# A change to a kernel

A Trainium2 kernel in raw Bass for eight cores. Each change is traced through the code before it is run; then its result is given, and at the end why.

## The inputs

From the reference program:

~~~python
kernel_name = 'mk_recurrent_d1_jaxref_4096_8803b8'
def setup_inputs(seed: int = 0):
    np.random.seed(seed)
    _w = jnp.asarray
    def _L0_attn_setup():
        import jax, jax.numpy as jnp
        import numpy as np
        EMBED = 4096
        H = 32
        KV = 8
        D = EMBED // H
        REP = H // KV
        def _rope(t, cos, sin):
            t = t.reshape(*t.shape[:-1], 2, D // 2)
            t1, t2 = (t[..., 0, :], t[..., 1, :])
            return jnp.concatenate([t1 * cos - t2 * sin, t1 * sin + t2 * cos], axis=-1)
        key = jax.random.key(seed)
        ks = jax.random.split(key, 7)
        B, S = (1, 2048)
        x = jax.random.normal(ks[0], (B, S, EMBED), dtype=jnp.float32)
        wq = jax.random.normal(ks[1], (EMBED, EMBED), dtype=jnp.float32) * 0.02
        bq = jax.random.normal(ks[2], (EMBED,), dtype=jnp.float32) * 0.02
        wk = jax.random.normal(ks[3], (EMBED, KV * D), dtype=jnp.float32) * 0.02
        bk = jax.random.normal(ks[4], (KV * D,), dtype=jnp.float32) * 0.02
        wv = jax.random.normal(ks[5], (EMBED, KV * D), dtype=jnp.float32) * 0.02
        bv = jax.random.normal(ks[6], (KV * D,), dtype=jnp.float32) * 0.02
        return {'x': x, 'wq': wq, 'bq': bq, 'wk': wk, 'bk': bk, 'wv': wv, 'bv': bv}
    _L0_attn_in = _L0_attn_setup()
    def _L0_ffn_setup():
        import jax, jax.numpy as jnp
        import numpy as np
        def sparsemax(z):
            E = z.shape[-1]
            z_sorted = -jnp.sort(-z, axis=-1)
            z_cum = jnp.cumsum(z_sorted, axis=-1)
            k = jnp.arange(1, E + 1, dtype=z.dtype)
            support = 1.0 + k * z_sorted > z_cum
            k_z = jnp.sum(support, axis=-1, keepdims=True)
            tau_sum = jnp.take_along_axis(z_cum, k_z.astype(jnp.int32) - 1, axis=-1)
            tau = (tau_sum - 1.0) / k_z.astype(z.dtype)
            return jnp.maximum(z - tau, 0.0)
        key = jax.random.key(seed)
        ks = jax.random.split(key, 6)
        B, S, D_IN, D_OUT, E, R = (8, 2048, 4096, 4096, 8, 16)
        x = jax.random.normal(ks[0], (B, S, D_IN), dtype=jnp.float32)
        W_base = jax.random.normal(ks[1], (D_OUT, D_IN), dtype=jnp.float32) * D_IN ** (-0.5)
        b_base = jax.random.normal(ks[2], (D_OUT,), dtype=jnp.float32) * 0.01
        W_router = jax.random.normal(ks[3], (E, D_IN), dtype=jnp.float32) * D_IN ** (-0.5)
        b_router = jnp.zeros((E,), dtype=jnp.float32)
        lora_A = jax.random.normal(ks[4], (E, D_IN, R), dtype=jnp.float32) * D_IN ** (-0.5)
        lora_B = jnp.zeros((E, R, D_OUT), dtype=jnp.float32)
        return {'x': x, 'W_base': W_base, 'b_base': b_base, 'W_router': W_router, 'b_router': b_router, 'lora_A': lora_A, 'lora_B': lora_B}
    _L0_ffn_in = _L0_ffn_setup()
    _d = {
        "L0_attn_x": _L0_attn_in["x"],
        "L0_attn_wq": _L0_attn_in["wq"],
        "L0_attn_bq": _L0_attn_in["bq"],
        "L0_attn_wk": _L0_attn_in["wk"],
        "L0_attn_bk": _L0_attn_in["bk"],
        "L0_attn_wv": _L0_attn_in["wv"],
        "L0_attn_bv": _L0_attn_in["bv"],
        "L0_ffn_W_base": _L0_ffn_in["W_base"],
        "L0_ffn_b_base": _L0_ffn_in["b_base"],
        "L0_ffn_W_router": _L0_ffn_in["W_router"],
        "L0_ffn_b_router": _L0_ffn_in["b_router"],
        "L0_ffn_lora_A": _L0_ffn_in["lora_A"],
        "L0_ffn_lora_B": _L0_ffn_in["lora_B"],
    }
    _x0 = _d["L0_attn_x"]
    _d["L0_attn_x"] = jax.random.normal(jax.random.fold_in(jax.random.key(seed), 1), (4, 2048, 4096), dtype=_x0.dtype)
    del _x0
    return _d
~~~

## The kernel

This version passes the check below.

~~~python
import numpy as np
from contextlib import ExitStack
import concourse.bass as bass
import concourse.mybir as mybir
from concourse.bass_utils import run_bass_kernel_spmd
F32 = mybir.dt.float32
BF16 = mybir.dt.bfloat16
AF = mybir.ActivationFunctionType
ALU = mybir.AluOpType
AX = mybir.AxisListType.X
DM = 4096
SEQ = 2048
NH = 16
NKV = 4
NT = 16
RSC = 0.08838834764831843
GUARD = (1.02 * RSC) ** 2
PRO = 64
FILLS = [("K", 0, b) for b in range(4)] + [("Q", 0, b) for b in range(4)]
for _h in range(NH):
    FILLS += [("G", _h, b) for b in range(4)]
    if _h % 4 == 1 and _h // 4 < 3:
        FILLS += [("K", _h // 4 + 1, b) for b in range(4)]
    if _h < NH - 1:
        FILLS += [("Q", _h + 1, b) for b in range(4)]
NMM = {"K": 32, "Q": 32, "G": 33}
COST = {"K": 1, "Q": 1, "G": 1}
def plan():
    steps = [[] for _ in range(PRO + 64 * NH)]
    done = [0] * len(FILLS)
    def spread(which, at):
        total = sum(NMM[FILLS[f][0]] * COST[FILLS[f][0]] for f in which)
        spent, k, j = 0, 0, 0
        for i, st in enumerate(at):
            while k < len(which) and spent * len(at) < total * (i + 1):
                f = which[k]
                kind = FILLS[f][0]
                need = (total * (i + 1) - spent * len(at) + COST[kind] * len(at) - 1) // (COST[kind] * len(at))
                n = min(NMM[kind] - j, max(1, need))
                steps[st].append((f, j, j + n))
                spent += n * COST[kind]
                j += n
                if j == NMM[kind]:
                    done[f] = st
                    k, j = k + 1, 0
    spread(list(range(8)), list(range(PRO)))
    f0 = 8
    for h in range(NH):
        n = 4 + (4 if h % 4 == 1 and h // 4 < 3 else 0) + (4 if h < NH - 1 else 0)
        base = PRO + 64 * h
        if h < NH - 1:
            spread(list(range(f0, f0 + n)), list(range(base, base + 64)))
        else:
            for b in range(4):
                spread([f0 + b], list(range(base + (0, 10, 24, 38)[b], base + (10, 24, 38, 52)[b])))
        f0 += n
    return steps, done
STEPS, DONE = plan()
ROPES = [f for f in range(len(FILLS)) if FILLS[f][0] != "G"]
GATES = [f for f in range(len(FILLS)) if FILLS[f][0] == "G"]
ROPE_OF = {f: i for i, f in enumerate(ROPES)}
GATE_OF = {(FILLS[f][1], FILLS[f][2]): i for i, f in enumerate(GATES)}
ROPE_Q = {(FILLS[f][1], FILLS[f][2]): i for i, f in enumerate(ROPES) if FILLS[f][0] == "Q"}
def at_step(fills, later, first=0):
    out = {}
    for i, f in enumerate(fills):
        out.setdefault(DONE[f] + later + (first if DONE[f] < PRO else 0), []).append(i)
    return out
ROPE_EV, ROPE_DO, ROPE_SQ = at_step(ROPES, 1), at_step(ROPES, 2), at_step(ROPES, 5)
ROPE_PT, ROPE_NM, ROPE_MX = at_step(ROPES, 6), at_step(ROPES, 8, 4), at_step(ROPES, 9, 4)
GATE_U, GATE_T, GATE_Y = at_step(GATES, 1), at_step(GATES, 3), at_step(GATES, 4)
LAST = PRO + 64 * NH + 10
BLOCKS = [FILLS[f][:2] for f in range(0, len(FILLS), 4)]
NB = len(BLOCKS)
BLOCK_AT = {}
for _w in range(2, NB):
    BLOCK_AT.setdefault(DONE[4 * (_w - 2) + 3] + 1, []).append(_w)
def av_steps(n):
    i = n % 16
    if n == 64 * NH:
        return [n - 3, n - 2, n - 1]
    if i == 0:
        return [n - 3, n - 2, n - 1] if n else []
    return [n - 3] if i >= 3 else []
def build_nc():
    nc = bass.Bass("TRN2", target_bir_lowering=False)
    xb = nc.dram_tensor("xb", [SEQ, DM], F32, kind="ExternalInput").ap()
    xr = nc.dram_tensor("xr", [64, 128, 512], F32, kind="ExternalInput").ap()
    wvp = nc.dram_tensor("wvp", [128, 32 * 512], F32, kind="ExternalInput").ap()
    law = nc.dram_tensor("law", [128, 32 * 136], F32, kind="ExternalInput").ap()
    wblk = nc.dram_tensor("wblk", [NB, 128, 33 * 128], F32, kind="ExternalInput").ap()
    bq2 = nc.dram_tensor("bq2", [128, NH], F32, kind="ExternalInput").ap()
    bk2 = nc.dram_tensor("bk2", [128, NKV], F32, kind="ExternalInput").ap()
    bb2 = nc.dram_tensor("bb2", [128, NH], F32, kind="ExternalInput").ap()
    bvr = nc.dram_tensor("bvr", [1, 512], F32, kind="ExternalInput").ap()
    brr = nc.dram_tensor("brr", [1, 8], F32, kind="ExternalInput").ap()
    cosf = nc.dram_tensor("cosf", [128, SEQ], F32, kind="ExternalInput").ap()
    ssin = nc.dram_tensor("ssin", [128, SEQ], F32, kind="ExternalInput").ap()
    i128 = nc.dram_tensor("i128", [128, 128], F32, kind="ExternalInput").ap()
    m32 = nc.dram_tensor("m32", [128, 128], F32, kind="ExternalInput").ap()
    out = nc.dram_tensor("out", [64, 128, 512], F32, kind="ExternalOutput").ap()
    es = ExitStack()
    SB = lambda n, sh, d: es.enter_context(nc.sbuf_tensor(n, sh, d))
    with es:
        xnt = SB("xnt", [128, 4 * 32 * 512], BF16)
        vt = SB("vt", [128, 16 * 4 * 130], BF16)
        ar = SB("ar", [128, 32000], BF16)
        c_id = SB("c_id", [128, 128], BF16)
        c_m32 = SB("c_m32", [128, 128], BF16)
        c_bq = SB("c_bq", [128, NH], F32)
        c_bk = SB("c_bk", [128, NKV], F32)
        c_bb = SB("c_bb", [128, NH], F32)
        c_br = SB("c_br", [128, 8], F32)
        c_eps = SB("c_eps", [128, 1], F32)
        c_scr = SB("c_scr", [128, 1], F32)
        kmx = SB("kmx", [128, 4], F32)
        part = SB("part", [128, 32], BF16)
        nmx = SB("nmx", [128, 2], F32)
        kmax2 = SB("kmax2", [128, 2], F32)
        qmx = SB("qmx", [128, 8], F32)
        bnd2 = SB("bnd2", [128, 8], F32)
        c_half = SB("c_half", [128, 1], F32)
        root = SB("root", [128, 8], F32)
        cneg = SB("cneg", [128, 8], F32)
        rz = SB("rz", [128, 4], F32)
        bank = [es.enter_context(nc.psum_tensor(f"pb{i}", [128, 512], F32)) for i in range(8)]
        xn4 = xnt[:].rearrange("p (tb fc c) -> p tb fc c", tb=4, c=512)
        vt4 = vt[:].rearrange("p (t k c) -> p t k c", t=16, c=130)
        def b16(o, n):
            return ar[:, o // 2:o // 2 + n]
        def f32(o, n):
            return ar[:, o // 2:o // 2 + 2 * n].bitcast(F32)
        wslot = [b16(0, 4224), b16(8448, 4224)]
        c_cos, c_sin = b16(16896, 2048), b16(20992, 2048)
        qch = [b16(25088 + 1024 * i, 512) for i in range(5)]
        qraw, qsw = b16(30208, 512), b16(31232, 512)
        exps = [b16(32256 + 1024 * i, 512) for i in range(4)]
        ych = [b16(36352 + 1024 * i, 512) for i in range(4)]
        turned, wide, wideT = b16(44544, 512), f32(45568, 32), f32(45696, 32)
        ubuf, tbuf, prod = f32(40448, 512), f32(42496, 512), f32(44544, 512)
        xo = [f32(46592, 512), f32(48640, 512)]
        yfeat = b16(50688, 512)
        hwT = b16(51712, 2048)
        kt = [b16(55808, 2048), b16(59904, 2048)]
        wv4 = b16(0, 16384).rearrange("p (k fc c) -> p k fc c", k=4, c=128)
        xs = [b16(32768, 4096), b16(40960, 4096), b16(51712, 4096)]
        bvrow = f32(49152, 512)
        law3 = b16(32768, 4352).rearrange("p (fc c) -> p fc c", c=136)
        bst = f32(60416, 48)
        mv = f32(60608, 2)
        sdv, rsd, nmr = f32(60616, 1), f32(60620, 1), f32(60624, 1)
        htok = b16(59904, 2048)
        zl, rv, mf = f32(41984, 128), f32(42496, 128), f32(43008, 128)
        tau, sr, cnt, rc = f32(43520, 16), f32(43584, 16), f32(43648, 16), f32(43712, 16)
        z3, rv3, mf3 = (a.rearrange("p (t c) -> p t c", c=8) for a in (zl, rv, mf))
        sem = lambda n: es.enter_context(nc.semaphore(n))
        s_cst, s_id, s_m32, s_law, s_cs = sem("s_cst"), sem("s_id"), sem("s_m32"), sem("s_law"), sem("s_cs")
        s_x = [sem("s_x0"), sem("s_x1"), sem("s_x2")]
        s_wv = [sem(f"s_wv{i}") for i in range(4)]
        s_w = [sem("s_w0"), sem("s_w1")]
        s_xl = [sem("s_xl0"), sem("s_xl1")]
        s_out = [sem("s_out0"), sem("s_out1")]
        s_yt = sem("s_yt")
        s_tr, s_v, s_lg, s_fill, s_s, s_av = sem("s_tr"), sem("s_v"), sem("s_lg"), sem("s_fill"), sem("s_s"), sem("s_av")
        s_prt = sem("s_prt")
        s_nrm, s_htr = sem("s_nrm"), sem("s_htr")
        s_fev = [sem("s_fev0"), sem("s_fev1")]
        s_sd, s_tev, s_exp, s_sq, s_t, s_hwT = sem("s_sd"), sem("s_tev"), sem("s_exp"), sem("s_sq"), sem("s_t"), sem("s_hwT")
        s_ini, s_var, s_xn, s_vadd, s_lev, s_hw = sem("s_ini"), sem("s_var"), sem("s_xn"), sem("s_vadd"), sem("s_lev"), sem("s_hw")
        s_rope, s_nmax, s_bq, s_y, s_avf, s_res = sem("s_rope"), sem("s_nmax"), sem("s_bq"), sem("s_y"), sem("s_avf"), sem("s_res")
        s_root, s_bnd = sem("s_root"), sem("s_bnd")
        block = es.enter_context(nc.Block())
        @block.gpsimd
        def _(e):
            def x_load(t):
                e.dma_start(out=xs[t % 3], in_=xb[128 * t:128 * t + 128, :]).then_inc(s_x[t % 3], 16)
            def wv_load(k):
                e.dma_start(out=wv4[:, k, :, :].rearrange("p fc c -> p (fc c)"),
                            in_=wvp[:, 4096 * k:4096 * k + 4096]).then_inc(s_wv[k], 16)
            x_load(0)
            e.dma_start(out=c_id[:], in_=i128).then_inc(s_id, 16)
            e.dma_start(out=c_m32[:], in_=m32).then_inc(s_m32, 16)
            x_load(1)
            wv_load(0)
            x_load(2)
            wv_load(1)
            for t in range(3, NT):
                e.wait_ge(s_tr, 4 * (t - 2))
                x_load(t)
                if t < 5:
                    wv_load(t - 1)
            e.wait_ge(s_tr, 4 * NT)
            e.dma_start(out=law3.rearrange("p fc c -> p (fc c)"), in_=law).then_inc(s_law, 16)
            e.wait_ge(s_v, NT)
            e.dma_start(out=wslot[0], in_=wblk[0]).then_inc(s_w[0], 16)
            e.dma_start(out=c_cos, in_=cosf).then_inc(s_cs, 16)
            e.dma_start(out=c_sin, in_=ssin).then_inc(s_cs, 16)
            e.dma_start(out=wslot[1], in_=wblk[1]).then_inc(s_w[1], 16)
            for st in range(LAST):
                for r in ROPE_MX.get(st, ()):
                    kind, h, b = FILLS[ROPES[r]]
                    if kind == "Q":
                        u = 4 * h + b
                        e.wait_ge(s_bq, u + 1)
                        e.tensor_tensor(root[:, u % 8:u % 8 + 1], bnd2[:, u % 8:u % 8 + 1], c_half[:],
                                        ALU.pow).then_inc(s_root, 1)
                        e.wait_ge(s_root, u + 1)
                        e.tensor_scalar(cneg[:, u % 8:u % 8 + 1], root[:, u % 8:u % 8 + 1], -1.0, None,
                                        ALU.mult).then_inc(s_bnd, 1)
                for w in BLOCK_AT.get(st, ()):
                    e.wait_ge(s_fill, 4 * (w - 2) + 4)
                    e.dma_start(out=wslot[w % 2], in_=wblk[w]).then_inc(s_w[w % 2], 16)
        @block.sync
        def _(e):
            e.dma_start(out=c_bq[:], in_=bq2).then_inc(s_cst, 16)
            e.dma_start(out=c_bk[:], in_=bk2).then_inc(s_cst, 16)
            e.dma_start(out=c_bb[:], in_=bb2).then_inc(s_cst, 16)
            e.dma_start(out=c_br[:], in_=brr.partition_broadcast(128)).then_inc(s_cst, 16)
            e.dma_start(out=bvrow, in_=bvr.partition_broadcast(128)).then_inc(s_cst, 16)
            e.wait_ge(s_vadd, NT)
            for u in range(2):
                e.dma_start(out=xo[u], in_=xr[u]).then_inc(s_xl[u], 16)
            for st in range(LAST):
                n = st - PRO
                for g in GATE_Y.get(st, ()):
                    e.wait_ge(s_y, g + 1)
                    if g >= 1:
                        e.wait_ge(s_yt, 16 * g)
                    if g >= 4:
                        e.wait_ge(s_avf, g - 3)
                    e.dma_start_transpose(out=ych[g % 4].rearrange("p (t c) -> p t c", c=128), in_=yfeat).then_inc(s_yt, 16)
                if n % 16 == 1 and 1 < n <= 64 * NH + 1:
                    u = n // 16 - 1
                    e.wait_ge(s_res, u + 1)
                    e.dma_start(out=out[u], in_=xo[u % 2]).then_inc(s_out[u % 2], 16)
                    if u + 2 < 64:
                        e.wait_ge(s_out[u % 2], 16 * (u // 2 + 1))
                        e.dma_start(out=xo[u % 2], in_=xr[u + 2]).then_inc(s_xl[u % 2], 16)
            e.wait_ge(s_out[0], 16 * 32)
            e.wait_ge(s_out[1], 16 * 32)
        @block.vector
        def _(e):
            e.memset(vt4[:, :, :, 128:130], 2.0)
            e.memset(c_half[:], 0.5)
            e.memset(c_eps[:], 1e-5).then_inc(s_ini, 1)
            def vadd(t):
                e.wait_ge(s_v, t + 1)
                if t == 0:
                    e.wait_ge(s_cst, 80)
                e.tensor_tensor(vt4[:, t, :, 0:128], bank[4 + t % 4][:].rearrange("p (k c) -> p k c", c=128),
                                bvrow.rearrange("p (k c) -> p k c", c=128), ALU.add).then_inc(s_vadd, 1)
            for t in range(NT):
                x = xs[t % 3]
                e.wait_ge(s_x[t % 3], 16 * (t // 3 + 1))
                for i in range(8):
                    e.bn_stats(bst[:, 6 * i:6 * i + 6], x[:, 512 * i:512 * i + 512])
                e.drain()
                e.bn_aggr(mv, bst).then_inc(s_var, 1)
                e.wait_ge(s_sd, t + 1)
                e.reciprocal(rsd, sdv)
                e.drain()
                e.tensor_scalar(nmr, mv[:, 0:1], rsd, -1.0, ALU.mult, ALU.mult)
                e.drain()
                e.tensor_scalar(x, x, rsd, nmr, ALU.mult, ALU.add).then_inc(s_xn, 1)
                if t == 4:
                    vadd(0)
                if t == 5:
                    vadd(1)
                    vadd(2)
                if t >= 5:
                    vadd(t - 2)
            vadd(NT - 2)
            vadd(NT - 1)
            for t in range(NT):
                e.wait_ge(s_lg, t + 1)
                e.tensor_tensor(z3[:, t, :], bank[t % 2][:, 128:136], c_br[:], ALU.add)
                e.tensor_copy(htok[:, 128 * t:128 * t + 128], bank[t % 2][:, 0:128]).then_inc(s_lev, 1)
            tau_b = tau.unsqueeze(2).to_broadcast([128, 16, 8])
            def sparse_first():
                e.drain()
                e.reduce_sum(tau, z3, axis=AX)
                e.drain()
                e.tensor_scalar(tau, tau, -1.0, 0.125, ALU.add, ALU.mult)
            def sparse_turn():
                e.drain()
                e.tensor_tensor(rv3, z3, tau_b, ALU.subtract)
                e.drain()
                e.tensor_scalar(rv, rv, 0.0, None, ALU.max)
                e.drain()
                e.tensor_scalar(mf, rv, 1e30, 1.0, ALU.mult, ALU.min)
                e.reduce_sum(sr, rv3, axis=AX)
                e.drain()
                e.reduce_sum(cnt, mf3, axis=AX)
                e.drain()
                e.reciprocal(rc, cnt)
                e.drain()
                e.scalar_tensor_tensor(out=sr, in0=sr, scalar=-1.0, in1=rc, op0=ALU.add, op1=ALU.mult)
                e.drain()
                e.tensor_tensor(tau, tau, sr, ALU.add)
            def sparse_end():
                e.drain()
                e.tensor_tensor(rv3, z3, tau_b, ALU.subtract)
                e.drain()
                e.tensor_scalar(rv, rv, 0.0, None, ALU.max)
                e.drain()
                h3 = htok.rearrange("p (g c) -> p g c", c=16)
                e.tensor_tensor(h3, h3, rv.unsqueeze(2).to_broadcast([128, 128, 16]), ALU.mult).then_inc(s_hw, 1)
            def finish(u):
                h, b = u // 4, u % 4
                e.wait_ge(s_av, 16 * (u + 1))
                e.wait_ge(s_yt, 16 * (GATE_OF[(h, b)] + 1))
                e.wait_ge(s_xl[u % 2], 16 * (u // 2 + 1))
                for k in range(2):
                    zc = bank[3 + k][:].rearrange("p (i c) -> p i c", c=256)[:, :, 128]
                    e.reciprocal(rz[:, 2 * k:2 * k + 2], zc)
                e.drain()
                if u >= 1:
                    e.wait_ge(s_res, u)
                for i in range(4):
                    mm = e.scalar_tensor_tensor(out=prod[:, 128 * i:128 * i + 128],
                                                in0=bank[3 + i // 2][:, 256 * (i % 2):256 * (i % 2) + 128],
                                                scalar=rz[:, i:i + 1], in1=ych[b][:, 128 * i:128 * i + 128],
                                                op0=ALU.mult, op1=ALU.mult)
                mm.then_inc(s_avf, 1)
                e.drain()
                e.tensor_tensor(xo[u % 2], prod, xo[u % 2], ALU.add).then_inc(s_res, 1)
            def rope(r):
                f = ROPES[r]
                kind, h, b = FILLS[f]
                e.wait_ge(s_fev[f % 2], f // 2 + 1)
                if r == 0:
                    e.wait_ge(s_cs, 32)
                if r >= 1:
                    e.wait_ge(s_prt, r)
                e.tensor_copy(qsw[0:64, :], qraw[64:128, :])
                e.tensor_copy(qsw[64:128, :], qraw[0:64, :])
                e.drain()
                e.tensor_tensor(qraw, qraw, c_cos[:, 512 * b:512 * b + 512], ALU.mult)
                e.tensor_tensor(qsw, qsw, c_sin[:, 512 * b:512 * b + 512], ALU.mult)
                e.drain()
                if kind == "Q":
                    c = 4 * h + b
                    if c >= 5:
                        e.wait_ge(s_s, 16 * (c - 4))
                    dst = qch[c % 5]
                else:
                    if h >= 2:
                        e.wait_ge(s_s, 256 * (h - 1))
                    dst = kt[h % 2][:, 512 * b:512 * b + 512]
                e.tensor_tensor(dst, qraw, qsw, ALU.add).then_inc(s_rope, 1)
            def norm_part(r, ends):
                e.wait_ge(s_sq, r + 1)
                if ends:
                    e.wait_ge(s_res, ends)
                if r >= 1:
                    e.wait_ge(s_prt, r)
                if r >= 2:
                    e.wait_ge(s_nrm, r - 1)
                e.transpose(turned, qsw)
                e.drain()
                with nc.allow_low_precision(reason="quarter sums of the squares in the norm bound, as the squares"):
                    e.reduce_sum(part[:, 16 * (r % 2):16 * (r % 2) + 16], turned.rearrange("p (b j) -> p b j", j=32),
                                 axis=AX).then_inc(s_prt, 1)
            def norm_max(r, ends):
                kind, h, b = FILLS[ROPES[r]]
                e.wait_ge(s_nrm, r + 1)
                if ends:
                    e.wait_ge(s_res, ends)
                e.reduce_max(nmx[:, r % 2:r % 2 + 1], bank[7][:, 0:16], axis=AX).then_inc(s_nmax, 1)
                e.drain()
                e.tensor_copy(wide, nmx[:, r % 2:r % 2 + 1].to_broadcast([128, 32]))
                e.drain()
                e.transpose(wideT, wide)
                e.drain()
                if kind == "K":
                    e.reduce_max(kmx[:, b:b + 1], wideT, axis=AX)
                    if b == 3:
                        e.drain()
                        e.reduce_max(kmax2[:, h % 2:h % 2 + 1], kmx[:], axis=AX)
                else:
                    u = 4 * h + b
                    e.reduce_max(qmx[:, u % 8:u % 8 + 1], wideT, axis=AX)
                    e.drain()
                    e.tensor_scalar(bnd2[:, u % 8:u % 8 + 1], qmx[:, u % 8:u % 8 + 1], kmax2[:, h // 4 % 2:h // 4 % 2 + 1], GUARD,
                                    ALU.mult, ALU.mult).then_inc(s_bq, 1)
            def gate_u(g):
                f = GATES[g]
                h = FILLS[f][1]
                e.wait_ge(s_fill, f + 1)
                if g >= 1:
                    e.wait_ge(s_y, g)
                e.tensor_scalar(ubuf, bank[5 + f % 2][:], c_bb[:, h:h + 1], None, ALU.add).then_inc(s_fev[f % 2], 1)
            def gate_y(g):
                e.wait_ge(s_t, g + 1)
                if g >= 1:
                    e.wait_ge(s_yt, 16 * g)
                e.scalar_tensor_tensor(out=yfeat, in0=tbuf, scalar=1.0, in1=ubuf,
                                       op0=ALU.add, op1=ALU.mult).then_inc(s_y, 1)
            for st in range(LAST):
                n = st - PRO
                if n % 16 == 1 and 1 < n <= 64 * NH + 1:
                    finish(n // 16 - 1)
                if st == 0:
                    sparse_first()
                if st in range(2, 42, 5):
                    sparse_turn()
                if st == 44:
                    sparse_end()
                for g in GATE_U.get(st, ()):
                    gate_u(g)
                for g in GATE_Y.get(st, ()):
                    gate_y(g)
                for r in ROPE_DO.get(st, ()):
                    rope(r)
                ends = min(max((n - 1) // 16, 0), 64)
                for r in ROPE_PT.get(st, ()):
                    norm_part(r, ends)
                for r in ROPE_MX.get(st, ()):
                    norm_max(r, ends)
        @block.scalar
        def _(e):
            e.wait_ge(s_ini, 1)
            e.activation(c_scr[:], c_eps[:], AF.Sqrt, bias=c_eps[:], scale=1.0)
            for t in range(NT):
                e.wait_ge(s_var, t + 1)
                e.activation(sdv, mv[:, 1:2], AF.Sqrt, bias=c_eps[:], scale=1.0).then_inc(s_sd, 1)
                tb, c0 = t // 4, 128 * (t % 4)
                for i in range(4):
                    e.wait_ge(s_tr, t * 4 + i + 1)
                    e.copy(xn4[:, tb, 8 * i:8 * i + 8, c0:c0 + 128],
                           bank[i][:].bitcast(BF16).rearrange("p (fc c) -> p fc c", c=128)).then_inc(s_tev, 1)
            for st in range(LAST):
                n = st - PRO
                if 0 <= n < 64 * NH:
                    u = n // 16
                    if n % 16 == 0:
                        e.wait_ge(s_bnd, u + 1)
                    e.wait_ge(s_s, n + 1)
                    if n >= 4:
                        e.wait_ge(s_av, n - 3)
                    e.activation(exps[n % 4], bank[n % 3][:], AF.Exp, bias=cneg[:, u % 8:u % 8 + 1],
                                 scale=RSC).then_inc(s_exp, 1)
                for r in ROPE_EV.get(st, ()):
                    f = ROPES[r]
                    kind, h, b = FILLS[f]
                    e.wait_ge(s_fill, f + 1)
                    if r == 0:
                        e.wait_ge(s_cst, 80)
                    else:
                        e.wait_ge(s_rope, r)
                    e.activation(qraw, bank[5 + f % 2][:], AF.Identity,
                                 bias=(c_bq if kind == "Q" else c_bk)[:, h:h + 1], scale=1.0).then_inc(s_fev[f % 2], 1)
                for g in GATE_T.get(st, ()):
                    f = GATES[g]
                    e.wait_ge(s_fev[f % 2], f // 2 + 1)
                    if g >= 1:
                        e.wait_ge(s_y, g)
                    e.activation(tbuf, ubuf, AF.Tanh, bias=0.0, scale=0.5).then_inc(s_t, 1)
                for r in ROPE_SQ.get(st, ()):
                    kind, h, b = FILLS[ROPES[r]]
                    e.wait_ge(s_rope, r + 1)
                    src = qch[(4 * h + b) % 5] if kind == "Q" else kt[h % 2][:, 512 * b:512 * b + 512]
                    e.activation(qsw, src, AF.Square, bias=0.0, scale=1.0).then_inc(s_sq, 1)
                if st == 50:
                    for k in range(2):
                        e.wait_ge(s_htr, k + 1)
                        e.copy(hwT[:, 1024 * k:1024 * k + 1024], bank[3 + k][:].bitcast(BF16)).then_inc(s_hwT, 1)
        @block.tensor
        def _(e):
            def tile_of(t):
                return xn4[:, t // 4, :, 128 * (t % 4):128 * (t % 4) + 128]
            def turn(t):
                if t == 0:
                    e.wait_ge(s_id, 16)
                e.wait_ge(s_xn, t + 1)
                for i in range(4):
                    if t >= 1:
                        e.wait_ge(s_tev, 4 * (t - 1) + i + 1)
                    pt = bank[i][:].bitcast(BF16)
                    for j in range(8):
                        fc = 8 * i + j
                        mm = e.transpose(pt[:, 128 * j:128 * j + 128], xs[t % 3][:, 128 * fc:128 * fc + 128], c_id[:])
                    mm.then_inc(s_tr, 1)
            def value(t, k, n):
                e.wait_ge(s_tev, 4 * t + 4)
                e.wait_ge(s_wv[k + n - 1], 16)
                if t >= 4:
                    e.wait_ge(s_vadd, t - 3)
                for fc in range(32):
                    mm = e.matmul(bank[4 + t % 4][:, 128 * k:128 * (k + n)], tile_of(t)[:, fc, :],
                                  wv4[:, k:k + n, fc, :], start=fc == 0, stop=fc == 31)
                if k + n == 4:
                    mm.then_inc(s_v, 1)
            turn(0)
            value(0, 0, 1)
            turn(1)
            value(1, 0, 1)
            value(0, 1, 1)
            turn(2)
            value(1, 1, 1)
            value(2, 0, 1)
            value(2, 1, 1)
            value(0, 2, 1)
            value(1, 2, 1)
            turn(3)
            value(2, 2, 1)
            value(3, 0, 1)
            value(3, 1, 1)
            value(3, 2, 1)
            value(0, 3, 1)
            turn(4)
            value(1, 3, 1)
            value(2, 3, 1)
            value(3, 3, 1)
            for t in range(4, NT):
                if t + 1 < NT:
                    turn(t + 1)
                value(t, 0, 4)
            e.wait_ge(s_law, 16)
            for t in range(NT):
                if t >= 2:
                    e.wait_ge(s_lev, t - 1)
                else:
                    e.wait_ge(s_tev, 4 * NT)
                for fc in range(32):
                    mm = e.matmul(bank[t % 2][:, 0:136], tile_of(t)[:, fc, :], law3[:, fc, :], start=fc == 0, stop=fc == 31)
                mm.then_inc(s_lg, 1)
            def fill(f, j0, j1):
                kind, h, b = FILLS[f]
                w = f // 4
                ps = bank[5 + f % 2]
                wt = wslot[w % 2]
                if j0 == 0:
                    if f % 4 == 0:
                        e.wait_ge(s_w[w % 2], 16 * (w // 2 + 1))
                    if f == 0:
                        e.wait_ge(s_vadd, NT)
                    elif f == 1:
                        e.wait_ge(s_vadd, NT)
                    else:
                        e.wait_ge(s_fev[f % 2], f // 2)
                for j in range(j0, j1):
                    if kind == "G":
                        if f == GATES[0] and j == 32:
                            e.wait_ge(s_hwT, 2)
                        mm = e.matmul(ps[:], wt[:, 128 * j:128 * j + 128],
                                      xn4[:, b, j, :] if j < 32 else hwT[:, 512 * b:512 * b + 512],
                                      start=j == 0, stop=j == 32)
                    else:
                        mm = e.matmul(ps[:], wt[:, 128 * j:128 * j + 128], xn4[:, b, j, :], start=j == 0, stop=j == 31)
                if j1 == NMM[kind]:
                    mm.then_inc(s_fill, 1)
            def values(m):
                u, i = m // 16, m % 16
                e.wait_ge(s_exp, m + 1)
                if m == 0:
                    e.wait_ge(s_hwT, 2)
                elif i == 0:
                    e.wait_ge(s_avf, u)
                for k in range(4):
                    mm = e.matmul(bank[3 + k // 2][:, 256 * (k % 2):256 * (k % 2) + 129],
                                  exps[m % 4][:, 128 * k:128 * k + 128], vt4[:, i, u // 16, 0:129],
                                  start=i == 0 and k % 2 == 0, stop=i == 15, skip_group_check=True)
                mm.then_inc(s_av, 1)
            for st in range(PRO + 64 * NH + 1):
                n = st - PRO
                if 0 <= n < 64 * NH:
                    u, i = n // 16, n % 16
                    h, b = u // 4, u % 4
                    if i == 0:
                        e.wait_ge(s_rope, ROPE_Q[(h, b)] + 1)
                    if n < 3:
                        e.wait_ge(s_lev, NT)
                    else:
                        e.wait_ge(s_exp, n - 2)
                    e.matmul(bank[n % 3][:], kt[h // 4 % 2][:, 128 * i:128 * i + 128], qch[u % 5],
                             start=True, stop=True).then_inc(s_s, 1)
                if st < PRO + 64 * NH:
                    for f, j0, j1 in STEPS[st]:
                        fill(f, j0, j1)
                for r in ROPE_NM.get(st, ()):
                    e.wait_ge(s_prt, r + 1)
                    if r >= 1:
                        e.wait_ge(s_nmax, r)
                    else:
                        e.wait_ge(s_m32, 16)
                        e.wait_ge(s_lev, NT)
                    e.matmul(bank[7][:, 0:16], c_m32[:], part[:, 16 * (r % 2):16 * (r % 2) + 16],
                             start=True, stop=True).then_inc(s_nrm, 1)
                if st == 48:
                    e.wait_ge(s_hw, 1)
                    for t in range(NT):
                        mm = e.transpose(bank[3 + t // 8][:].bitcast(BF16)[:, 128 * (t % 8):128 * (t % 8) + 128],
                                         htok[:, 128 * t:128 * t + 128], c_id[:])
                        if t % 8 == 7:
                            mm.then_inc(s_htr, 1)
                if n >= 0:
                    for m in av_steps(n):
                        values(m)
    return nc
def _host_consts():
    inv = 10000.0 ** (-(np.arange(0, 128, 2, dtype=np.float64) / 128.0))
    t = np.arange(SEQ, dtype=np.float64)
    ang = inv[:, None] * t[None, :]
    cos = np.cos(ang)
    sin = np.sin(ang)
    return dict(cosf=np.concatenate([cos, cos], 0).astype(np.float32),
                ssin=np.concatenate([-sin, sin], 0).astype(np.float32),
                m32=np.tile(np.eye(32, dtype=np.float32), (4, 4)),
                i128=np.eye(128, dtype=np.float32))
def _cols(m):
    return np.ascontiguousarray(m.reshape(32, 128, -1).transpose(1, 0, 2).reshape(128, -1))
_NC = None
def kernel(L0_attn_x, L0_attn_wq, L0_attn_bq, L0_attn_wk, L0_attn_bk, L0_attn_wv,
           L0_attn_bv, L0_ffn_W_base, L0_ffn_b_base, L0_ffn_W_router, L0_ffn_b_router,
           L0_ffn_lora_A, L0_ffn_lora_B):
    global _NC
    if _NC is None:
        _NC = build_nc()
    nc = _NC
    x = np.ascontiguousarray(np.asarray(L0_attn_x, dtype=np.float32))
    wq, bq = np.asarray(L0_attn_wq, np.float32), np.asarray(L0_attn_bq, np.float32)
    wk, bk = np.asarray(L0_attn_wk, np.float32), np.asarray(L0_attn_bk, np.float32)
    wv, bv = np.asarray(L0_attn_wv, np.float32), np.asarray(L0_attn_bv, np.float32)
    wb, bb = np.asarray(L0_ffn_W_base, np.float32).T, np.asarray(L0_ffn_b_base, np.float32)
    la = np.asarray(L0_ffn_lora_A, np.float32).transpose(1, 0, 2).reshape(DM, 128)
    lb = np.asarray(L0_ffn_lora_B, np.float32).reshape(128, DM)
    wr = np.asarray(L0_ffn_W_router, np.float32).T
    C = _host_consts()
    C["law"] = _cols(np.concatenate([la, wr], 1))
    C["brr"] = np.ascontiguousarray(np.asarray(L0_ffn_b_router, np.float32).reshape(1, 8))
    halves = []
    for p in range(2):
        m = dict(C)
        wblk = np.zeros((NB, 128, 33 * 128), np.float32)
        for i, (kind, h) in enumerate(BLOCKS):
            if kind == "K":
                c0 = (p * NKV + h) * 128
                wblk[i, :, :4096] = _cols(wk[:, c0:c0 + 128])
            else:
                c0 = (p * NH + h) * 128
                wblk[i, :, :4096] = _cols((wq if kind == "Q" else wb)[:, c0:c0 + 128])
                if kind == "G":
                    wblk[i, :, 4096:] = lb[:, c0:c0 + 128]
        m["wblk"] = wblk
        m["wvp"] = np.concatenate([_cols(wv[:, c:c + 128]) for c in range(p * 512, p * 512 + 512, 128)], 1)
        m["bq2"] = np.ascontiguousarray(bq[p * 2048:p * 2048 + 2048].reshape(NH, 128).T)
        m["bk2"] = np.ascontiguousarray(bk[p * 512:p * 512 + 512].reshape(NKV, 128).T)
        m["bvr"] = np.ascontiguousarray(bv[p * 512:p * 512 + 512].reshape(1, 512))
        m["bb2"] = np.ascontiguousarray(bb[p * 2048:p * 2048 + 2048].reshape(NH, 128).T)
        halves.append(m)
    in_maps = []
    for c in range(8):
        m = dict(halves[c % 2])
        xc = x[c // 2]
        m["xb"] = xc
        xh = xc[:, (c % 2) * 2048:(c % 2) * 2048 + 2048].reshape(4, 4, 128, NH, 128)
        m["xr"] = np.ascontiguousarray(xh.transpose(3, 0, 2, 1, 4).reshape(64, 128, 512))
        in_maps.append(m)
    res = run_bass_kernel_spmd(nc, in_maps, core_ids=list(range(8)))
    outp = np.empty((4, SEQ, DM), dtype=np.float32)
    for c in range(8):
        o = res.results[c]["out"].reshape(NH, 4, 128, 4, 128).transpose(1, 3, 2, 0, 4)
        outp[c // 2, :, (c % 2) * 2048:(c % 2) * 2048 + 2048] = o.reshape(SEQ, 2048)
    return outp
~~~

## The check

Each version is built for the chip and then run in the instruction-level simulator with its race detector on. The run must end, and the outputs must be finite and agree with the reference within bounds. A version can fail by a data race, a semaphore race, a deadlock, NaN or inf, wrong values, a read of memory that it has not written, or a refusal by the build. The simulator fills memory that was never written with NaN and refuses most reads of bytes that still belong to an earlier tile.

## Change 1, to the kernel above

~~~diff
--- before.py
+++ after.py
@@ -13,6 +13,7 @@
 NH = 16
 NKV = 4
 NT = 16
+NPT = 5
 RSC = 0.08838834764831843
 GUARD = (1.02 * RSC) ** 2
 PRO = 64
@@ -52,7 +53,7 @@
             spread(list(range(f0, f0 + n)), list(range(base, base + 64)))
         else:
             for b in range(4):
-                spread([f0 + b], list(range(base + (0, 10, 24, 38)[b], base + (10, 24, 38, 52)[b])))
+                spread([f0 + b], list(range(base + (0, 9, 23, 37)[b], base + (9, 23, 37, 51)[b])))
         f0 += n
     return steps, done
 STEPS, DONE = plan()
@@ -135,13 +136,14 @@
         qch = [b16(25088 + 1024 * i, 512) for i in range(5)]
         qraw, qsw = b16(30208, 512), b16(31232, 512)
         exps = [b16(32256 + 1024 * i, 512) for i in range(4)]
-        ych = [b16(36352 + 1024 * i, 512) for i in range(4)]
+        yft = [b16(36352 + 1024 * i, 512) for i in range(3)]
+        yc = b16(39424, 512)
         turned, wide, wideT = b16(44544, 512), f32(45568, 32), f32(45696, 32)
         ubuf, tbuf, prod = f32(40448, 512), f32(42496, 512), f32(44544, 512)
         xo = [f32(46592, 512), f32(48640, 512)]
-        yfeat = b16(50688, 512)
         hwT = b16(51712, 2048)
         kt = [b16(55808, 2048), b16(59904, 2048)]
+        yps = bank[7][:, 256:512]
         wv4 = b16(0, 16384).rearrange("p (k fc c) -> p k fc c", k=4, c=128)
         xs = [b16(32768, 4096), b16(40960, 4096), b16(51712, 4096)]
         bvrow = f32(49152, 512)
@@ -149,6 +151,7 @@
         bst = f32(60416, 48)
         mv = f32(60608, 2)
         sdv, rsd, nmr = f32(60616, 1), f32(60620, 1), f32(60624, 1)
+        id32, m32f = f32(51200, 128), f32(61952, 128)
         htok = b16(59904, 2048)
         zl, rv, mf = f32(41984, 128), f32(42496, 128), f32(43008, 128)
         tau, sr, cnt, rc = f32(43520, 16), f32(43584, 16), f32(43648, 16), f32(43712, 16)
@@ -156,30 +159,34 @@
         sem = lambda n: es.enter_context(nc.semaphore(n))
         s_cst, s_id, s_m32, s_law, s_cs = sem("s_cst"), sem("s_id"), sem("s_m32"), sem("s_law"), sem("s_cs")
         s_x = [sem("s_x0"), sem("s_x1"), sem("s_x2")]
+        s_xp = [[sem(f"s_xp{t}_{q}") for q in range(4)] for t in range(NPT)]
         s_wv = [sem(f"s_wv{i}") for i in range(4)]
         s_w = [sem("s_w0"), sem("s_w1")]
         s_xl = [sem("s_xl0"), sem("s_xl1")]
         s_out = [sem("s_out0"), sem("s_out1")]
-        s_yt = sem("s_yt")
         s_tr, s_v, s_lg, s_fill, s_s, s_av = sem("s_tr"), sem("s_v"), sem("s_lg"), sem("s_fill"), sem("s_s"), sem("s_av")
-        s_prt = sem("s_prt")
+        s_prt, s_yt = sem("s_prt"), sem("s_yt")
         s_nrm, s_htr = sem("s_nrm"), sem("s_htr")
         s_fev = [sem("s_fev0"), sem("s_fev1")]
+        s_yc = sem("s_yc")
         s_sd, s_tev, s_exp, s_sq, s_t, s_hwT = sem("s_sd"), sem("s_tev"), sem("s_exp"), sem("s_sq"), sem("s_t"), sem("s_hwT")
-        s_ini, s_var, s_xn, s_vadd, s_lev, s_hw = sem("s_ini"), sem("s_var"), sem("s_xn"), sem("s_vadd"), sem("s_lev"), sem("s_hw")
+        s_ini, s_idc, s_mc, s_var, s_xn, s_vadd, s_lev, s_hw = sem("s_ini"), sem("s_idc"), sem("s_mc"), sem("s_var"), sem("s_xn"), sem("s_vadd"), sem("s_lev"), sem("s_hw")
         s_rope, s_nmax, s_bq, s_y, s_avf, s_res = sem("s_rope"), sem("s_nmax"), sem("s_bq"), sem("s_y"), sem("s_avf"), sem("s_res")
         s_root, s_bnd = sem("s_root"), sem("s_bnd")
         block = es.enter_context(nc.Block())
         @block.gpsimd
         def _(e):
             def x_load(t):
-                e.dma_start(out=xs[t % 3], in_=xb[128 * t:128 * t + 128, :]).then_inc(s_x[t % 3], 16)
+                if t < NPT:
+                    for q in range(4):
+                        e.dma_start(out=xs[t % 3][:, 1024 * q:1024 * q + 1024],
+                                    in_=xb[128 * t:128 * t + 128, 1024 * q:1024 * q + 1024]).then_inc(s_xp[t][q], 16)
+                else:
+                    e.dma_start(out=xs[t % 3], in_=xb[128 * t:128 * t + 128, :]).then_inc(s_x[t % 3], 16)
             def wv_load(k):
                 e.dma_start(out=wv4[:, k, :, :].rearrange("p fc c -> p (fc c)"),
                             in_=wvp[:, 4096 * k:4096 * k + 4096]).then_inc(s_wv[k], 16)
             x_load(0)
-            e.dma_start(out=c_id[:], in_=i128).then_inc(s_id, 16)
-            e.dma_start(out=c_m32[:], in_=m32).then_inc(s_m32, 16)
             x_load(1)
             wv_load(0)
             x_load(2)
@@ -212,6 +219,9 @@
                     e.dma_start(out=wslot[w % 2], in_=wblk[w]).then_inc(s_w[w % 2], 16)
         @block.sync
         def _(e):
+            e.dma_start(out=id32, in_=i128).then_inc(s_id, 16)
+            e.wait_ge(s_tr, 12)
+            e.dma_start(out=m32f, in_=m32).then_inc(s_m32, 16)
             e.dma_start(out=c_bq[:], in_=bq2).then_inc(s_cst, 16)
             e.dma_start(out=c_bk[:], in_=bk2).then_inc(s_cst, 16)
             e.dma_start(out=c_bb[:], in_=bb2).then_inc(s_cst, 16)
@@ -222,13 +232,6 @@
                 e.dma_start(out=xo[u], in_=xr[u]).then_inc(s_xl[u], 16)
             for st in range(LAST):
                 n = st - PRO
-                for g in GATE_Y.get(st, ()):
-                    e.wait_ge(s_y, g + 1)
-                    if g >= 1:
-                        e.wait_ge(s_yt, 16 * g)
-                    if g >= 4:
-                        e.wait_ge(s_avf, g - 3)
-                    e.dma_start_transpose(out=ych[g % 4].rearrange("p (t c) -> p t c", c=128), in_=yfeat).then_inc(s_yt, 16)
                 if n % 16 == 1 and 1 < n <= 64 * NH + 1:
                     u = n // 16 - 1
                     e.wait_ge(s_res, u + 1)
@@ -249,10 +252,15 @@
                     e.wait_ge(s_cst, 80)
                 e.tensor_tensor(vt4[:, t, :, 0:128], bank[4 + t % 4][:].rearrange("p (k c) -> p k c", c=128),
                                 bvrow.rearrange("p (k c) -> p k c", c=128), ALU.add).then_inc(s_vadd, 1)
+            e.wait_ge(s_id, 16)
+            e.tensor_copy(c_id[:], id32).then_inc(s_idc, 1)
             for t in range(NT):
                 x = xs[t % 3]
-                e.wait_ge(s_x[t % 3], 16 * (t // 3 + 1))
+                if t >= NPT:
+                    e.wait_ge(s_x[t % 3], 16 * (t // 3 - (NPT - 1 - t % 3) // 3))
                 for i in range(8):
+                    if t < NPT and i % 2 == 0:
+                        e.wait_ge(s_xp[t][i // 2], 16)
                     e.bn_stats(bst[:, 6 * i:6 * i + 6], x[:, 512 * i:512 * i + 512])
                 e.drain()
                 e.bn_aggr(mv, bst).then_inc(s_var, 1)
@@ -261,8 +269,11 @@
                 e.drain()
                 e.tensor_scalar(nmr, mv[:, 0:1], rsd, -1.0, ALU.mult, ALU.mult)
                 e.drain()
-                e.tensor_scalar(x, x, rsd, nmr, ALU.mult, ALU.add).then_inc(s_xn, 1)
+                e.tensor_scalar(x[:, :2048], x[:, :2048], rsd, nmr, ALU.mult, ALU.add).then_inc(s_xn, 1)
+                e.tensor_scalar(x[:, 2048:], x[:, 2048:], rsd, nmr, ALU.mult, ALU.add).then_inc(s_xn, 1)
                 if t == 4:
+                    e.wait_ge(s_m32, 16)
+                    e.tensor_copy(c_m32[:], m32f).then_inc(s_mc, 1)
                     vadd(0)
                 if t == 5:
                     vadd(1)
@@ -306,9 +317,8 @@
                 h3 = htok.rearrange("p (g c) -> p g c", c=16)
                 e.tensor_tensor(h3, h3, rv.unsqueeze(2).to_broadcast([128, 128, 16]), ALU.mult).then_inc(s_hw, 1)
             def finish(u):
-                h, b = u // 4, u % 4
                 e.wait_ge(s_av, 16 * (u + 1))
-                e.wait_ge(s_yt, 16 * (GATE_OF[(h, b)] + 1))
+                e.wait_ge(s_yc, u + 1)
                 e.wait_ge(s_xl[u % 2], 16 * (u // 2 + 1))
                 for k in range(2):
                     zc = bank[3 + k][:].rearrange("p (i c) -> p i c", c=256)[:, :, 128]
@@ -319,7 +329,7 @@
                 for i in range(4):
                     mm = e.scalar_tensor_tensor(out=prod[:, 128 * i:128 * i + 128],
                                                 in0=bank[3 + i // 2][:, 256 * (i % 2):256 * (i % 2) + 128],
-                                                scalar=rz[:, i:i + 1], in1=ych[b][:, 128 * i:128 * i + 128],
+                                                scalar=rz[:, i:i + 1], in1=yc[:, 128 * i:128 * i + 128],
                                                 op0=ALU.mult, op1=ALU.mult)
                 mm.then_inc(s_avf, 1)
                 e.drain()
@@ -392,9 +402,11 @@
                 e.tensor_scalar(ubuf, bank[5 + f % 2][:], c_bb[:, h:h + 1], None, ALU.add).then_inc(s_fev[f % 2], 1)
             def gate_y(g):
                 e.wait_ge(s_t, g + 1)
-                if g >= 1:
-                    e.wait_ge(s_yt, 16 * g)
-                e.scalar_tensor_tensor(out=yfeat, in0=tbuf, scalar=1.0, in1=ubuf,
+                if g >= 3:
+                    e.wait_ge(s_yt, g - 2)
+                half = lambda a: a.rearrange("p (two c) -> p two c", two=2)
+                e.scalar_tensor_tensor(out=yft[g % 3].rearrange("p (c two) -> p two c", two=2),
+                                       in0=half(tbuf), scalar=1.0, in1=half(ubuf),
                                        op0=ALU.add, op1=ALU.mult).then_inc(s_y, 1)
             for st in range(LAST):
                 n = st - PRO
@@ -427,8 +439,8 @@
                 tb, c0 = t // 4, 128 * (t % 4)
                 for i in range(4):
                     e.wait_ge(s_tr, t * 4 + i + 1)
-                    e.copy(xn4[:, tb, 8 * i:8 * i + 8, c0:c0 + 128],
-                           bank[i][:].bitcast(BF16).rearrange("p (fc c) -> p fc c", c=128)).then_inc(s_tev, 1)
+                    e.copy(xn4[:, tb, 8 * i:8 * i + 8, c0:c0 + 128].rearrange("p (g two) c -> p g two c", two=2),
+                           bank[i][:].bitcast(BF16).rearrange("p (g c two) -> p g two c", g=4, two=2)).then_inc(s_tev, 1)
             for st in range(LAST):
                 n = st - PRO
                 if 0 <= n < 64 * NH:
@@ -440,6 +452,13 @@
                         e.wait_ge(s_av, n - 3)
                     e.activation(exps[n % 4], bank[n % 3][:], AF.Exp, bias=cneg[:, u % 8:u % 8 + 1],
                                  scale=RSC).then_inc(s_exp, 1)
+                if n % 16 == 15 and 0 <= n < 64 * NH:
+                    u = n // 16
+                    e.wait_ge(s_yt, u + 1)
+                    if u >= 1:
+                        e.wait_ge(s_avf, u)
+                    e.copy(yc.rearrange("p (two g c) -> p two g c", two=2, g=2),
+                           yps.bitcast(BF16).rearrange("p (g c two) -> p two g c", g=2, two=2)).then_inc(s_yc, 1)
                 for r in ROPE_EV.get(st, ()):
                     f = ROPES[r]
                     kind, h, b = FILLS[f]
@@ -472,43 +491,45 @@
             def turn(t):
                 if t == 0:
                     e.wait_ge(s_id, 16)
-                e.wait_ge(s_xn, t + 1)
                 for i in range(4):
+                    if i % 2 == 0:
+                        e.wait_ge(s_xn, 2 * t + i // 2 + 1)
                     if t >= 1:
                         e.wait_ge(s_tev, 4 * (t - 1) + i + 1)
-                    pt = bank[i][:].bitcast(BF16)
-                    for j in range(8):
-                        fc = 8 * i + j
-                        mm = e.transpose(pt[:, 128 * j:128 * j + 128], xs[t % 3][:, 128 * fc:128 * fc + 128], c_id[:])
+                    for j in range(4):
+                        g = 4 * i + j
+                        mm = e.transpose(bank[i][:, 128 * j:128 * j + 128],
+                                         xs[t % 3].bitcast(F32)[:, 128 * g:128 * g + 128], id32)
                     mm.then_inc(s_tr, 1)
             def value(t, k, n):
-                e.wait_ge(s_tev, 4 * t + 4)
                 e.wait_ge(s_wv[k + n - 1], 16)
                 if t >= 4:
                     e.wait_ge(s_vadd, t - 3)
                 for fc in range(32):
+                    if fc % 8 == 0:
+                        e.wait_ge(s_tev, 4 * t + fc // 8 + 1)
                     mm = e.matmul(bank[4 + t % 4][:, 128 * k:128 * (k + n)], tile_of(t)[:, fc, :],
                                   wv4[:, k:k + n, fc, :], start=fc == 0, stop=fc == 31)
                 if k + n == 4:
                     mm.then_inc(s_v, 1)
             turn(0)
+            turn(1)
             value(0, 0, 1)
-            turn(1)
             value(1, 0, 1)
+            turn(2)
+            value(2, 0, 1)
             value(0, 1, 1)
-            turn(2)
             value(1, 1, 1)
-            value(2, 0, 1)
             value(2, 1, 1)
+            turn(3)
+            value(3, 0, 1)
+            value(3, 1, 1)
             value(0, 2, 1)
             value(1, 2, 1)
-            turn(3)
             value(2, 2, 1)
-            value(3, 0, 1)
-            value(3, 1, 1)
             value(3, 2, 1)
+            turn(4)
             value(0, 3, 1)
-            turn(4)
             value(1, 3, 1)
             value(2, 3, 1)
             value(3, 3, 1)
@@ -562,6 +583,7 @@
                                   exps[m % 4][:, 128 * k:128 * k + 128], vt4[:, i, u // 16, 0:129],
                                   start=i == 0 and k % 2 == 0, stop=i == 15, skip_group_check=True)
                 mm.then_inc(s_av, 1)
+            norms = 0
             for st in range(PRO + 64 * NH + 1):
                 n = st - PRO
                 if 0 <= n < 64 * NH:
@@ -583,17 +605,31 @@
                     if r >= 1:
                         e.wait_ge(s_nmax, r)
                     else:
-                        e.wait_ge(s_m32, 16)
+                        e.wait_ge(s_mc, 1)
                         e.wait_ge(s_lev, NT)
+                    if n >= 16:
+                        e.wait_ge(s_yc, n // 16)
+                    norms = r + 1
                     e.matmul(bank[7][:, 0:16], c_m32[:], part[:, 16 * (r % 2):16 * (r % 2) + 16],
                              start=True, stop=True).then_inc(s_nrm, 1)
                 if st == 48:
                     e.wait_ge(s_hw, 1)
+                    e.wait_ge(s_idc, 1)
                     for t in range(NT):
                         mm = e.transpose(bank[3 + t // 8][:].bitcast(BF16)[:, 128 * (t % 8):128 * (t % 8) + 128],
                                          htok[:, 128 * t:128 * t + 128], c_id[:])
                         if t % 8 == 7:
                             mm.then_inc(s_htr, 1)
+                if n >= 0 and n % 16 == 15:
+                    u = n // 16
+                    e.wait_ge(s_y, GATE_OF[(u // 4, u % 4)] + 1)
+                    e.wait_ge(s_nmax, norms)
+                    if u >= 1:
+                        e.wait_ge(s_yc, u)
+                    for g in range(2):
+                        mm = e.transpose(yps[:, 128 * g:128 * g + 128],
+                                         yft[u % 3].bitcast(F32)[:, 128 * g:128 * g + 128], id32)
+                    mm.then_inc(s_yt, 1)
                 if n >= 0:
                     for m in av_steps(n):
                         values(m)
@@ -609,7 +645,7 @@
                 m32=np.tile(np.eye(32, dtype=np.float32), (4, 4)),
                 i128=np.eye(128, dtype=np.float32))
 def _cols(m):
-    return np.ascontiguousarray(m.reshape(32, 128, -1).transpose(1, 0, 2).reshape(128, -1))
+    return np.ascontiguousarray(m.reshape(16, 128, 2, -1).transpose(1, 0, 2, 3).reshape(128, -1))
 _NC = None
 def kernel(L0_attn_x, L0_attn_wq, L0_attn_bq, L0_attn_wk, L0_attn_bk, L0_attn_wv,
            L0_attn_bv, L0_ffn_W_base, L0_ffn_b_base, L0_ffn_W_router, L0_ffn_b_router,
~~~

### Trace

**Step 1. Hunks in order.**
- `NPT = 5`; last head's gate fills shift to (0,9,23,37)/(9,23,37,51).
- `ych` becomes three `yft` slots plus `yc`; `yfeat` goes; `yps` is bank 7, columns 256–511.
- `id32` at byte 51200, `m32f` at 61952; semaphores `s_xp` (20), `s_yc`, `s_idc`, `s_mc`.
- gpsimd: tiles 0–4 load in quarters; the `c_id`/`c_m32` loads move to sync in fp32. Sync also loses the DMA transposes.
- vector: casts, split normalise, new `gate_y` layout, `finish` on `yc`.
- scalar: new deinterleave in the `xn4` copy, and a `yps` to `yc` copy at n%16==15.
- tensor: fp32 pair transposes in `turn`, per-quarter waits and new order for `value`, `norms` bookkeeping, gate transposes.
- host: `_cols` row order.

**Step 2. Bytes in `ar`.** `f32(o, n)` covers o to o+4n. `yft` is 36352–39424 and `yc` 39424–40448, the old `ych` range; `ubuf` starts at 40448. `id32` is 51200–51712: `bvrow` ends at 51200, `xo[1]` at 50688, and `hwT`/`xs[2]` begin at 51712. It stays intact all run. `m32f` is 61952–62464, inside `htok` and `kt[1]`, clear of `bst` (ends 60608) and the small scalars (end 60628). Its only read is the vector copy at t==4; `htok` is written later by vector itself, with drains in between.

**Step 3. x loads and counts.** Quarter q holds columns 1024q onward, read by `bn_stats` i=2q and 2q+1; the wait at even i names `s_xp[t][i // 2]`. For t≥5: t=5 gives 16*(1-0)=16; t=6 gives 16*(2-1)=16; t=7 gives 16*(2-1)=16; t=15 gives 16*(5-1)=64, and tiles 6, 9, 12, 15 make four loads. Reuse of `xs` is still gated by `s_tr >= 4*(t-2)`, and `turn` still increments four times per tile.

**Step 4. Split normalise.** `s_xn` now rises twice per tile. `turn` waits 2t+1 before banks 0–1 and 2t+2 before banks 2–3. Banks 0–1 read fp32 columns 0–1023, bf16 columns 0–2047: exactly the first half. No other wait uses `s_xn`.

**Step 5. Do the pair transposes keep feature order?** Group g'=4i+j puts pair p, features 256g'+2p and +1, on partition p, with tokens along the bank. Scalar reads `(g c two)` as g, two, c and writes slot fc=2g'+two. So slot fc holds feature 256g'+2p+two. The new `_cols` reshapes to (16,128,2) and transposes to p, g', two, the same mapping, for `wvp`, `law` and `wblk`. `lb` contracts over LoRA rows and rightly bypasses it. Input, identity and output are all fp32, and the Trainium skill says transposes write the input dtype uncast to PSUM. Four 128-column outputs fill one bank. Scalar reading bf16 from PSUM is legal at element alignment.

**Step 6. `value` order.** fc%8==0 waits `s_tev >= 4t+fc//8+1`; copy i fills slots 8i to 8i+7. All sixteen (t,k) for t<4 appear once. `value(0,2)` needs wv2, issued after `s_tr>=4`; `value(0,3)` needs wv3, after `s_tr>=8`; both values follow turn(3) or later. Sync waits `s_tr>=12`, turn(2), before `m32f` and the `s_cst` loads; vector first needs those at t==4, after its t==4 `s_xn` increments. Turn(4) is thus free, then `value(0,3)` raises `s_v` for `vadd(0)`. No cycle here.

**Step 7. Gate layout.** `gate_y` interleaves token c with c+256. Transpose g gives partition p the pair tokens 128g+p and 256+128g+p, features along c. Scalar writes `(two g c)`, so block 2·two+g holds tokens 256·two+128g+p, which is block i as `finish` uses it.

**Step 8. Buffer reuse.** `gate_y(g)` waits `s_yt >= g-2`, the transpose of u=g-3 in the same slot. Scalar writes `yc` after `s_avf >= u`, i.e. finish(u-1) has read it; `finish(u)` waits `s_yc >= u+1`. The removed `s_yt` waits are thereby replaced.

**Step 9. Bank 7 conflicts.** In the step loop three engines touch it: PE, vector in `norm_max`, scalar in the new copy. The transposes wait `s_nmax >= norms`, so vector has finished all issued norm reads. Scalar reads after `s_yt`. The next norm matmul waits `s_yc >= n//16`: at n=16 that is 1, precisely the copy from n=15. A norm matmul at n=15 precedes the transposes in program order. So vector and scalar reads cannot overlap either, and no accumulating group is open when a start flag clears the bits.

**Step 10. Can the new waits cycle?** At n%16==15 scalar blocks before its own ROPE_EV, GATE_T and ROPE_SQ. If a norm matmul sits at that same step st, its `norm_max` is at vector step st+1, behind that step's rope, gate_y and norm_part. Those need scalar work of step st if a fill has DONE st-1 or a rope st-5 or a gate st-3.
Ordinary head, 260 matmuls over 64 steps: DONE = floor((c-1)/4.0625): G 7, 16, 24, 32; Q 40, 48, 55, 63. Q2 at 55 puts NM at 63, which is 15 mod 16. This is the dangerous case. At st=63 the harmful DONEs are rope 62, rope 58, gate 60; none exists. Q3 at 63 has EV at 64 and DO at 65. Vector therefore reaches `norm_max` at 64, whose `ends` (4h+3) was met by the finish at local 49. It closes.
K heads, rate 6.0625: ropes 26, 32, 37, 42, 48, 53, 58, 63. None is 7 mod 16. Prologue ropes end at 8f+7, NM at DONE+12; the last two give n=3 and n=11. Neither is 15.

**Step 11. Gate readiness.** Tightest: the ordinary G0, DONE 7, GATE_T 10, GATE_Y 11, needed at 15; the last head's gates are done at 8, 22, 36, 50, GATE_Y 12, 26, 40, 54, needed at 15, 31, 47, 63. The `yft` wait: g=4h+3 needs the u=4h transpose (local 15) at GATE_Y 36, or 25 on K heads. Both are later.

**Step 12. Remaining items.** PE waits `s_id` before `id32`, `s_idc` before `c_id`, `s_mc` before `c_m32`. Seventy-odd semaphores remain below the 256 on the core, of which some are reserved.

**Step 13. Weighing.** No step left a fault. The riskiest access is the shared bank 7, above all the norm matmul at local step 63 before the gate transposes; `e.wait_ge(s_nmax, norms)` orders it and the absence of a fill finishing at 62 keeps it from deadlocking. Residual risk is in fp32 pass-through of packed pairs. The forecast is a pass.

Verdict before the run: it passes the check (chance of passing: 88 in 100).

### Result

The version passed the check. It also gave the right result on a Trainium2 chip.

## Why change 1 passed

A near version failed with a data race:

~~~text
PsumBankConflict: PSUM bank conflict (core 0): PE WRITE(pb7) and the earlier DVE READ(pb7) both use PSUM bank 7, partitions 0-31, and nothing orders them: the earlier instruction is DVE instruction #421 and engine PE is only synchronized with DVE instructions through #420.
Prior Instruction I-1401 : DVE TensorReduce out=[dt.float32@nmx_set+1:[[2, 128], [1, 1]]] in=[dt.float32@pb7_set:[[512, 128], [1, 16]]] op=AluOpType.max axis=AxisListType.X  update:S[s_nmax]++1
[cut]
~~~

From that version to this one:

~~~diff
--- before.py
+++ after.py
@@ -54,5 +54,5 @@
         else:
             for b in range(4):
-                spread([f0 + b], list(range(base + (0, 10, 24, 38)[b], base + (10, 24, 38, 52)[b])))
+                spread([f0 + b], list(range(base + (0, 9, 23, 37)[b], base + (9, 23, 37, 51)[b])))
         f0 += n
     return steps, done
@@ -453,6 +453,6 @@
                     e.activation(exps[n % 4], bank[n % 3][:], AF.Exp, bias=cneg[:, u % 8:u % 8 + 1],
                                  scale=RSC).then_inc(s_exp, 1)
-                if n % 16 == 0 and 16 <= n <= 64 * NH:
-                    u = n // 16 - 1
+                if n % 16 == 15 and 0 <= n < 64 * NH:
+                    u = n // 16
                     e.wait_ge(s_yt, u + 1)
                     if u >= 1:
@@ -584,4 +584,5 @@
                                   start=i == 0 and k % 2 == 0, stop=i == 15, skip_group_check=True)
                 mm.then_inc(s_av, 1)
+            norms = 0
             for st in range(PRO + 64 * NH + 1):
                 n = st - PRO
@@ -607,4 +608,7 @@
                         e.wait_ge(s_mc, 1)
                         e.wait_ge(s_lev, NT)
+                    if n >= 16:
+                        e.wait_ge(s_yc, n // 16)
+                    norms = r + 1
                     e.matmul(bank[7][:, 0:16], c_m32[:], part[:, 16 * (r % 2):16 * (r % 2) + 16],
                              start=True, stop=True).then_inc(s_nrm, 1)
@@ -620,4 +624,5 @@
                     u = n // 16
                     e.wait_ge(s_y, GATE_OF[(u // 4, u % 4)] + 1)
+                    e.wait_ge(s_nmax, norms)
                     if u >= 1:
                         e.wait_ge(s_yc, u)
~~~

The riskiest place is bank 7, which now holds the norm sums (columns 0–15) and `yps` (columns 256–511). The Trainium skill says accesses by two engines to one bank and quadrant collide even at disjoint columns, so `e.reduce_max(nmx[...], bank[7][:, 0:16], ...)` must end before PE writes `yps`. The line that ensures it is `e.wait_ge(s_nmax, norms)`, with `norms = r + 1` set at each norm matmul.

The near version lacked it. Its message names a DVE max reading `pb7` columns 0–15, with PE synchronized only through #420. The output is `nmx+1`, so r is odd. The PE instruction is cut, but the DVE numbers place it at the first gate transposes, at n=15. There r=7 (last Q fill of head 0, DONE 63) has its matmul at n=11 and its max at n=12, while the latest DVE instruction that PE had waited for was `gate_y` at n=11, through `s_y`, just before that max. Counted through the vector code without its drains, that `gate_y` is #420 and the max is #421. In this version `norms` is 8 at n=15, so PE waits for that max.

The opposite order is closed by `e.wait_ge(s_yc, n // 16)` before a later norm matmul, so PE does not write bank 7 while scalar copies `yps`. In the kernel before change 1 the gate turned by DMA, so bank 7 had no such second use in this phase.

The trace in hindsight. The forecast was right. Step 9 decided it, quoting `s_nmax >= norms` as the order against DVE reads. One word of step 11 is off: it calls the ordinary G0 tightest (11 against 15), but the last head's first gate, in the same sentence, has less slack (12 against 15); both are in time. Steps 9 and 13 did not single out the r=7 read at n=12 before the transposes at n=15, the pair of the message; their line covers it too. Step 10's local-63 case was checked for deadlock and recounts correctly: DONE 55, matmul 63, max 64. The pass and the chip result settle the doubt left in step 13, fp32 pass-through of packed bf16 pairs, for this data.

To carry over. When a PSUM bank gains a second user at other columns, check that each new writer waits for the other engines' last reads of that bank, not just for its own operands.
